# A change to a kernel

A Trainium2 kernel in raw Bass. Each change is traced through the code before it is run; then its result is given, and at the end why.

## The inputs

From the reference program:

~~~python
kernel_name = 'mk_vit_tower_cls_d1_tok_img768_r4_33856c'
~~~

The reference program's inputs, by name, type and shape:

~~~text
x: float32 [64, 224, 224, 3]
cls_tok: float32 [1, 1, 192]
L0_tok_W: float32 [3840, 192]
L0_tok_b: float32 [192]
L0_attn_ww1: float32 [2304, 192]
L0_attn_ww2: float32 [192, 768]
L0_attn_bb2: float32 [192]
L0_attn_sx1: float32 []
L0_attn_zx1: float32 []
L0_attn_sw1: float32 []
L0_attn_zw1: float32 []
L0_attn_sq: float32 []
L0_attn_zq: float32 []
L0_attn_sk: float32 []
L0_attn_zk: float32 []
L0_attn_sa: float32 []
L0_attn_za: float32 []
L0_attn_sv: float32 []
L0_attn_zv: float32 []
L0_attn_sx2: float32 []
L0_attn_zx2: float32 []
L0_attn_sw2: float32 []
L0_attn_zw2: float32 []
L0_ffn_w_in: float32 [1024, 192]
L0_ffn_g_in: float32 [192]
L0_ffn_w_out: float32 [192, 512]
L0_ffn_g_out: float32 [512]
~~~

## The kernel

This version passes the check below. Parts that the changes do not touch are left out, as marked.

~~~python
import concourse.bass as bass
from concourse import mybir
from contextlib import ExitStack
def vit_tower_kernel(nc, xt, w_tok, tok_b, cls_tok, w1t, w2t, bb2, quant, w_in_t, g_in, w_out_t, g_out,
                     h_res, x_int, z_row, out):
    fp32, bf16, i16, i32 = mybir.dt.float32, mybir.dt.bfloat16, mybir.dt.int16, mybir.dt.int32
    ALU = mybir.AluOpType
    ACT = mybir.ActivationFunctionType
    AX = mybir.AxisListType
    B, N, D = out.shape
    HEADS, DH = 12, 64
    INNER = HEADS * DH
    KH = D // 2
    TOK = [(0, 128), (128, N - 128)]
    R1 = N - 128
    GRID = 14
    KC = 6
    HB = B // 2
    HID = g_out.shape[0]
    PACK = 6
    LN_EPS, RMS_EPS, Q_EPS = 1e-5, 1e-6, 1e-5
    SX1, ZX1, SW1, ZW1, SQ, ZQ, SK, ZK, SA, ZA, SV, ZV, SX2, ZX2, SW2, ZW2 = range(16)
    ctx = ExitStack()
    with ctx:
        def sb(name, shape, dt):
            return ctx.enter_context(nc.sbuf_tensor(name, shape, dt))
        def sem(name):
            return ctx.enter_context(nc.semaphore(name))
        def wait(eng, s, value):
            if isinstance(value, int) and value <= 0:
                return
            eng.wait_ge(s, value)
        def wait_apart(eng, s, value):
            wait(eng, s, value)
            if not isinstance(value, int):
                eng.sem_inc(s_apart[eng.engine], 1)
        psum = ctx.enter_context(nc.psum_tensor("psum", [128, 8, 512], fp32))
        ident = sb("ident", [128, 128], bf16)
# ... lines 39 to 48 left out
        F_Q, F_K, F_V, F_EXP, F_O, F_Y = range(6)
# ... lines 50 to 54 left out
        NR, NF, ND = KC * 5 * D, 4 * KC * D, 4 * D
        NX, NH = PACK * KC * 128, 2 * PACK * D
        NI, XW = PACK * D // 2, 256
# ... lines 58 to 60 left out
        big = sb("big", [128, o_st + 3 * INNER], fp32)
# ... lines 62 to 79 left out
        woutb = sb("woutb", [128, 4, D], bf16)
# ... lines 81 to 89 left out
        HN, NZ = HEADS * N, 224
        ex = big[:, 0:6 * HN].rearrange("p (i t h n) -> p i t h n", i=3, t=2, h=HEADS)
        zb = big[:, 6 * HN:8 * HN].rearrange("p (i h n) -> p i h n", i=2, h=HEADS)
        o_pt, n_pt = 8 * HN, 2 * HEADS * (N + 1)
# ... lines 94 to 143 left out
        s_pb = sem("probs_quantised")
        s_ob = sem("heads_quantised")
        s_added = [sem(f"attention_added_{p}") for p in range(2)]
        s_t = {k: sem("ffn_" + k) for k in (
            "stats", "mean_var", "zc", "amax", "vareps", "x_rms", "step", "factors", "dequant", "xi",
            "xT_summed", "xT_read", "hid", "silu", "y", "square", "yg", "y_amax", "yms", "y_rms",
            "yi", "yT_summed", "yT_read", "o_summed", "o_ready")}
        s_t3 = [sem(f"ffn_in_{p}") for p in range(2)]
        s_t3b = [sem(f"ffn_residual_{p}") for p in range(2)]
        s_sq0 = sem("ffn_first_square")
        s_wq = sem("weights_quantised")
        s_wdeq4 = sem("weight_scales_laid_out")
        s_wz = sem("w1_lower_rows_zeroed")
        s_wsc = sem("ternary_scale_step")
        s_t3o = [sem(f"ffn_stored_{p}") for p in range(2)]
        block = ctx.enter_context(nc.Block())
        INSIDE, TOP, BOTTOM, LEFT, RIGHT = 4, 1, 7, 3, 5
        CORNERS = [(0, 2), (6, 8)]
        P_IN = GRID - 2
        N_PACKS = P_IN + 5
        LAST = P_IN + 4
        STORED = [PACK * LAST * 16 + 16 * 10, PACK * LAST * 16]
        CONST_STEPS = 24
        PEEL = P_IN - 2
        MIXED = (1, 4)
        def weight_of(cls, chunk):
            quadrants = [(2 * chunk + half) // 3 for half in range(2)]
            hy, hxs = quadrants[0] // 2, [q % 2 for q in quadrants]
            row, col = cls // 3, cls % 3
            by_row = int((row == 0 and hy == 0) or (row == 2 and hy == 1))
            if col == 2 and chunk in MIXED:
                return wmix[:, MIXED.index(chunk), by_row, :]
            by_col = int((col == 0 and 0 in hxs) or (col == 2 and 1 in hxs))
            return weff[:, 2 * by_row + by_col, chunk, :]
# ... lines 178 to 198 left out
        FOLDS = len(list(folds()))
        SLOTS = [[("qk", 0, 2), ("qk", 1, 2)],
# ... lines 201 to 205 left out
        def pair_base(b):
            return b - b % 2 + 2
        PIECES = [p for slot in SLOTS for p in slot]
        FIRST = [sum(len(slot) for slot in SLOTS[:u]) for u in range(6)]
        PER = {"qk": 6, "v": 4, "o": 3, "y": 1}
        NP = len(PIECES)
        def exists(b, d):
            return 0 <= b + d < B
        def bank_of(b, n):
            return 5 + (NP * (b + 2) + n) % 3
        def before(b, n):
            for m in range(NP * b + n - 1, -3 * NP, -1):
                kind, k, d = PIECES[m % NP]
                if bank_of(m // NP, m % NP) == bank_of(b, n) and exists(m // NP, d):
                    return kind, PER[kind] * (m // NP + d) + k + 1
            return None
        ORD = [0, 2, 1, 3]
        def images():
            return [(-1, 1), (0, 0)], [(B - 1, (B - 1) % 2), (B, B % 2)]
        U1 = 6
        def has_unit(b, u):
            d = u // U1
            return exists(b, d)
        NT = B * N // 128
        RT = B * N - NT * 128
        NPAIR = NT // 2 + 1
        LAGS = 7
        UNROLL = 4
        h_att = h_res.rearrange("b n d -> (b n) d")
        x_rows = x_int[0:B * N, :].rearrange("(b n) d -> b n d", b=B)
        out = out.rearrange("b n d -> (b n) d")
        tin = sb("tin", [128, 2, 2, D], fp32)
        tres = sb("tres", [128, 2, 2, D], fp32)
        st3 = sb("st3", [128, 2, 2, 6], fp32)
        mv3 = sb("mv3", [128, 2, 2, 2], fp32)
        zc = sb("zc", [128, 2, 2, D], fp32)
        zi3 = sb("zi3", [128, 2, 2, D], i16)
        zT3 = sb("zT3", [KH, 2, 2, 2, 128], bf16)
        xflat = xring[:, :, :].rearrange("p a b -> p (a b)")
        yg = xflat[:, 0:4 * HID].rearrange("p (a b c) -> p a b c", a=2, b=2)
        silu, yy = [xflat[:, 2 * k * HID:2 * (k + 1) * HID].rearrange("p (a b) -> p a b", a=2) for k in (2, 3)]
        ysq = sb("ysq", [128, HID], bf16)
        yi3 = sb("yi3", [128, 2, 2, HID], i16)
        yT3 = xflat[:, 8 * HID:8 * HID + 512].bitcast(bf16).rearrange("p (a c n) -> p a c n", a=2, c=4)
        oo = sb("oo", [128, 2, 2, D], fp32)
        pt = sb("pt", [128, 2, 8, 2, 2], fp32)
        wdeq4 = sb("wdeq4", [128, 2, 2], fp32)
        MS, RMS, MAX, T_, A127, INV, S_, F_ = range(8)
        def val(which, par, k, rows, n=None):
            return pt[0:rows, (par, 1 - par)[which], k, which, 0:n]
        def pair_of(t):
            def pair(lag):
                if not isinstance(t, int):
                    return 128, 2
                return (128, 2) if 0 <= t - lag < NPAIR - 1 else (RT, 1) if t - lag == NPAIR - 1 else None
            return pair
        def over_pairs(eng, step):
            first = (LAGS + 3) // 2 * 2
            for t in range(first):
                step(t, t % 2)
            whole = (NPAIR - 1 - first) // UNROLL * UNROLL
            with eng.Fori(0, whole // UNROLL) as i:
                for j in range(UNROLL):
                    step(UNROLL * i + first + j, j % 2)
            for t in range(first + whole, NPAIR + LAGS):
                step(t, t % 2)
        def pair_rows(dram, j, rows, n):
            return dram[bass.ds(j * 256, rows * n), :].rearrange("(a p) d -> p a d", p=rows)
        def loads_of(j, par):
            return 16 * ((j - par) // 2 + 1) if isinstance(j, int) else 8 * (j - par) + 16
        def over_images(eng, step):
            for b in range(-2, B + 4):
                step(b, b % 2, b % 3)
        def dst_rows(dram, y, x, half, along_x):
            t0 = 1 + y * GRID + x
            img = dram[half * HB:(half + 1) * HB, :, :]
            if along_x:
                return img[:, bass.ds(t0, 4), :]
            return img[:, t0:t0 + 3 * GRID + 1:GRID, :]
        @block.sync
        def _(sp):
            sp.dma_start(wraw[:, :, :, :], w_tok).then_inc(s_wraw, 16)
            sp.dma_start(sc[:, :], quant.partition_broadcast(128)).then_inc(s_quant, 16)
            for dst, src in ((tokb, tok_b), (bb2b, bb2), (ginb, g_in), (goutb, g_out)):
                sp.dma_start(dst[:, :], src.partition_broadcast(128)).then_inc(s_bias, 16)
            sp.dma_start(clsb[:, :], cls_tok.partition_broadcast(B)).then_inc(s_bias, 16)
            sp.wait_ge(s_stepp, 4)
            sp.dma_start(x_int[B * N:B * N + 16, :], vi[0:16, 0, 0, 0:XW].bitcast(bf16)).then_inc(s_xpad, 16)
            def load_pack(i, last=False):
                for s in range(2 if last else PACK):
                    wait_apart(sp, s_emb, PACK * i + s - PACK + 1)
                    sp.dma_start(xring[:, s, :], xt[bass.ds(PACK * i + s, 1), :, :]
                                 .rearrange("a p n -> p (a n)")).then_inc(s_x[s], 16)
            load_pack(0)
            with sp.Fori(1, P_IN) as i:
                load_pack(i)
            for i in range(P_IN, LAST):
                load_pack(i)
            load_pack(LAST, last=True)
            for p in range(2):
                sp.wait_ge(s_st1[p], STORED[p])
            sp.wait_ge(s_xpad, 16)
            def load_xT(image):
                sp.dma_start_transpose(xT[:, image // 2 % 2, :, image % 2, :], x_int[image * N:image * N + NT16, :])\
                  .then_inc(s_xT[image % 4], 16)
            def image_step(b, par, tri):
                if exists(b, 4):
                    wait_apart(sp, full["v"], 4 * (b + 1))
                    load_xT(b + 4)
                if has_unit(b, -U1):
                    wait_apart(sp, s_zinv, b)
                    wait_apart(sp, s_zb, 48 * (b - 1))
                    for g in range(3):
                        sp.dma_start(z_row[g, :, :], zinv[g:128:32, 0:N]).then_inc(s_zrow, 16)
                    wait_apart(sp, s_zrow, 48 * b)
                    wait_apart(sp, s_pi, 2 * b - 4)
                    for g in range(3):
                        sp.dma_start(zb[:, 1 - par, 4 * g:4 * g + 4, :].rearrange("p h n -> p (h n)"),
                                     z_row[g, :, :].rearrange("h n -> (h n)").partition_broadcast(128))\
                          .then_inc(s_zb, 16)
            for image in range(2):
                load_xT(image)
            over_images(sp, image_step)
            for p in range(2):
                sp.wait_ge(s_added[p], 32 * (B // 2))
            def pair_step(t, par):
                if at := pair_of(t)(0):
                    r, n = at
                    wait_apart(sp, s_t["zc"], t - 1)
                    sp.dma_start(tin[0:r, par, 0:n, :], pair_rows(h_att, t, r, n)).then_inc(s_t3[par], 16)
            over_pairs(sp, pair_step)
            for p in range(2):
                sp.wait_ge(s_t3o[p], loads_of(NPAIR - 1 - (NPAIR - 1 - p) % 2, p))
        @block.scalar
        def _(act):
            def store(par, y, x, half, s, along_x):
                for src, dram in ((hp, h_res), (xb, x_rows)):
                    act.dma_start(dst_rows(dram, y, x, half, along_x),
                                  src[:, par, s, :]).then_inc(s_st1[par], 16)
            def store_pack(i, par, y, x, along_x):
                act.wait_ge(s_xb, i + 1)
                act.wait_ge(s_hp, i + 1)
                for s in range(PACK):
                    g, half = s // 2, s % 2
                    if along_x:
                        store(par, y, x + 4 * g, half, s, True)
                    else:
                        store(par, y + 4 * g, x, half, s, False)
            def load_weight(n):
                w = (w1t, w2t, w_in_t, w_out_t)[n]
                wait(act, s_stage_free, n)
                act.dma_start(stage[0:w.shape[0], 0:w.shape[1]], w).then_inc(s_stage_in, 16)
# ... lines 358 to 376 left out
            def added(image, par):
                return 32 * ((image - par) // 2) if isinstance(image, int) else 16 * (image - par)
            def read_piece(b, par, n):
# ... lines 380 to 399 left out
                elif kind == "y":
                    if im > 1:
                        wait(act, s_added[ip], added(im, ip))
                    act.activation(att[:, ip, :, :], psum[:, bank, 0:2 * D].rearrange("p (t d) -> p t d", t=2),
                                   ACT.Copy, scale=factor[F_Y]).then_inc(evac[kind], 1)
                else:
                    if k == 0:
# ... lines 407 to 415 left out
            def image_step(b, par, tri):
                n = 0
                for u in range(U1):
                    U = U1 * b + u
# ... lines 420 to 431 left out
            def pair_step(t, par):
                pair, oth = pair_of(t), 1 - par
                if at := pair(2):
                    r, n = at
                    act.wait_ge(s_t["xT_summed"], t - 1)
                    act.activation(zT3[:, par, 0:n, :, 0:r], psum[0:KH, 4, :].bitcast(i16)[:, 0:512]
                                   .rearrange("p (a c n) -> p a c n", a=2, c=2)[:, 0:n, :, 0:r], ACT.Copy)\
                       .then_inc(s_t["xT_read"], 1)
                if at := pair(5):
                    r, n = at
                    act.wait_ge(s_t["yT_summed"], t - 4)
                    act.activation(yT3[:, 0:n, :, 0:r], psum[:, 5, :].bitcast(i16)
                                   .rearrange("p (a c n) -> p a c n", a=2, c=4)[:, 0:n, :, 0:r], ACT.Copy)\
                       .then_inc(s_t["yT_read"], 1)
                if at := pair(3):
                    r, n = at
                    for a in range(n):
                        act.wait_ge(s_t["hid"], 2 * (t - 3) + a + 1)
                        act.wait_ge(s_t["dequant"], t - 2)
                        wait(act, s_t["y"], 2 * (t - 4) + a + 1)
                        act.activation(silu[0:r, a, :], psum[0:r, 2 * a + 1, :], ACT.Silu,
                                       scale=pt[0:r, oth, F_, 0, a:a + 1]).then_inc(s_t["silu"], 1)
                if at := pair(4):
                    r, n = at
                    act.wait_ge(s_t["factors"], t)
                    wait(act, s_t["yT_summed"], t - 5)
                    for a in range(n):
                        ins = act.activation(yi3[0:r, par, a, :], yg[0:r, par, a, :], ACT.Copy,
                                             scale=pt[0:r, oth, S_, 1, a:a + 1])
                    ins.then_inc(s_t["yi"], 1)
                if at := pair(1):
                    r, n = at
                    act.wait_ge(s_t["factors"], t)
                    wait(act, s_t["xT_summed"], t - 2)
                    for a in range(n):
                        ins = act.activation(zi3[0:r, oth, a, :], zc[0:r, oth, a, :], ACT.Copy,
                                             scale=pt[0:r, oth, S_, 0, a:a + 1])
                    ins.then_inc(s_t["xi"], 1)
                if at := pair(3):
                    r, n = at
                    for a in range(n):
# ... lines 473 to 480 left out
                        if a == 0:
                            ins.then_inc(s_sq0, 1)
                    if n == 1:
                        act.wait_ge(s_sq0, t - 2)
                        act.sem_inc(s_t["square"], 1)
                    else:
                        ins.then_inc(s_t["square"], 1)
                if pair(4) or pair(6):
                    wait(act, s_t["o_ready"], min(t - 5, NPAIR) if isinstance(t, int) else t - 5)
                if at := pair(4):
                    r, n = at
                    act.dma_start(tres[0:r, par, 0:n, :], pair_rows(h_att, t - 4, r, n)).then_inc(s_t3b[par], 16)
                if at := pair(6):
                    r, n = at
                    act.dma_start(pair_rows(out, t - 6, r, n), oo[0:r, par, 0:n, :]).then_inc(s_t3o[par], 16)
            for p in range(2):
                act.wait_ge(s_added[p], 32 * (B // 2))
            over_pairs(act, pair_step)
        @block.gpsimd
        def _(pool):
            nc.gpsimd.memset(ident[:, :], 0.0).then_inc(s_stepp, 1)
            nc.gpsimd.memset(ones[:, :], 1.0).then_inc(s_stepp, 1)
            nc.gpsimd.memset(neg_half[:, :], -0.5).then_inc(s_stepp, 1)
# ... lines 504 to 508 left out
            for count, (dst, one, two) in enumerate(folds()):
                if two is None:
                    pool.wait_ge(s_weff0, 4)
                    nc.gpsimd.tensor_copy(dst, one).then_inc(s_weffe, 1)
                else:
                    nc.gpsimd.tensor_tensor(dst, one, two, ALU.add).then_inc(s_weffe, 1)
                pool.wait_ge(s_weffe, count + 1)
            pool.wait_ge(s_bias, 80)
            pool.wait_ge(s_step, CONST_STEPS)
            def pack_factors(i, par, k, s0, s1, r):
# ... lines 519 to 525 left out
                nc.gpsimd.tensor_scalar(rs[0:r, par, s0:s1], rstd[0:r, s0:s1], inv[0:r, SX1:SX1 + 1], None,
                                        ALU.mult).then_inc(s_rs, 1)
                if not isinstance(i, int) or i > 1:
                    wait_apart(pool, s_st1[par], 16 * PACK * (i - par))
# ... lines 530 to 539 left out
            def image_step(b, par, tri):
                if has_unit(b, -4 * U1):
                    wait_apart(pool, evac["y"], b - 3)
                    for t, (t0, r) in enumerate(TOK):
                        pool.dma_start(h_res[bass.ds(b - 4, 1), t0:t0 + r, :].rearrange("a n d -> (a n) d"),
                                       att[0:r, par, t, :], accum_op=ALU.add).then_inc(s_added[par], 16)
            over_images(pool, image_step)
            def pair_step(t, par):
                pair, oth, g = pair_of(t), 1 - par, nc.gpsimd
                if at := pair(4):
                    r, n = at
                    wait_apart(pool, s_t["square"], t - 3)
                    wait_apart(pool, s_t["factors"], t - 2)
                    g.tensor_scalar(val(1, par, MS, r, n), val(1, par, T_, r, n), 1.0 / HID, RMS_EPS,
                                    ALU.mult, ALU.add).then_inc(s_t["yms"], 1)
                    pool.wait_ge(s_t["yms"], t - 3)
                    g.tensor_tensor(val(1, par, RMS, r, n), val(1, par, MS, r, n), neg_half[0:r, 0:n], ALU.pow)\
                        .then_inc(s_t["y_rms"], 1)
                if at := pair(0):
                    r, n = at
                    wait_apart(pool, s_t["mean_var"], t + 1)
                    wait_apart(pool, s_t["factors"], t - 1)
                    g.tensor_scalar(val(0, par, MS, r, n), mv3[0:r, par, 0:n, 1], 1.0 + RMS_EPS,
                                    LN_EPS * RMS_EPS, ALU.mult, ALU.add).then_inc(s_t["vareps"], 1)
                    pool.wait_ge(s_t["vareps"], t + 1)
                    g.tensor_tensor(val(0, par, RMS, r, n), val(0, par, MS, r, n), neg_half[0:r, 0:n], ALU.pow)\
                        .then_inc(s_t["x_rms"], 1)
                if at := pair(3):
                    r, n = at
                    for a in range(n):
                        pool.wait_ge(s_t["y"], 2 * (t - 3) + a + 1)
                        if a == 0:
                            wait(pool, s_t["yi"], t - 4)
                        g.tensor_tensor(yg[0:r, oth, a, :], yy[0:r, a, :], goutb[0:r, :], ALU.mult)\
                            .then_inc(s_t["yg"], 1)
            over_pairs(pool, pair_step)
        @block.vector
        def _(dve):
# ... lines 578 to 585 left out
            def const(ins):
                ins.then_inc(s_step, 1)
                n[0] += 1
                dve.wait_ge(s_step, n[0])
# ... lines 590 to 594 left out
            def col(t, k):
                return t[:, k:k + 1]
# ... lines 597 to 616 left out
            def clip(dst, src, s, r, which):
                return v.tensor_scalar(dst, src, lo[0:r, which:which + 1], hi[0:r, which:which + 1],
                                       ALU.max, ALU.min)
            def slot_stats(k, s, par, r, tile=None):
                if tile is None:
                    v.tensor_copy(hb[0:r, par, s, :], clsb[0:r, :]).then_inc(s_h, 1)
                else:
                    dve.wait_ge(s_emb, tile + 1)
                    v.tensor_tensor(hb[0:r, par, s, :], psum[0:r, s, 0:D], tokb[0:r, :], ALU.add).then_inc(s_h, 1)
                dve.wait_ge(s_h, k + 1)
                v.bn_stats(st[0:r, s, :], hb[0:r, par, s, :]).then_inc(s_st, 1)
            def quantise(i, par, k, s0, s1, r):
                dve.wait_ge(s_rs, k + 1)
                for s in range(s0, s1):
                    ins = v.tensor_scalar(xi[0:r, s, :], hb[0:r, par, s, :], mv[0:r, par, s, 0:1],
                                          rs[0:r, par, s:s + 1], ALU.subtract, ALU.mult)
                ins.then_inc(s_xi, 1)
                dve.wait_ge(s_xi, k + 1)
                if not isinstance(i, int) or i > 1:
                    wait(dve, s_st1[par], 16 * PACK * (i - par))
                clip(xb[0:r, par, s0:s1, 0:D], xi[0:r, s0:s1, :], None, r, ZX1)
                clip(xb[0:r, par, s0:s1, D:XW], xi[0:r, s0:s1, 128:D], None, r, ZX1).then_inc(s_xb, 1)
            def pack_step(i, par):
                if not isinstance(i, int) or i > 1:
                    dve.wait_ge(s_hp, i - 1)
                for s in range(PACK):
                    slot_stats(PACK * i + s, s, par, 128, PACK * i + s)
                wait_apart(dve, s_st, PACK * (i + 1))
                for s in range(PACK):
                    ins = v.bn_aggr(mv[:, par, s, :], st[:, s, :])
                ins.then_inc(s_mv, 1)
                if not isinstance(i, int) or i > 0:
                    quantise(i - 1, 1 - par, i - 1, 0, PACK, 128)
# ... lines 650 to 654 left out
            def quantise_weight(n, rows, cols, dst, scale, low, high):
                v.tensor_scalar(stage_i[0:rows, 0:cols], stage[0:rows, 0:cols], scale, None, ALU.mult)\
                    .then_inc(s_stage_free, 1)
                dve.wait_ge(s_stage_free, n + 1)
                v.tensor_scalar(dst, stage_i[0:rows, 0:cols], low, high, ALU.max, ALU.min).then_inc(s_wq, 1)
            def ternary_sum(k, rows, cols):
                v.tensor_reduce(wsum[0:rows, k:k + 1], stage[0:rows, 0:cols], AX.X, ALU.add,
                                apply_absolute_value=True).then_inc(s_wsum, 1)
            def ternary_weight(n, k, rows, cols, dst):
                dve.wait_ge(s_wmean, k + 1)
                v.tensor_scalar(wdeq[:, k:k + 1], psum[:, 7, k:k + 1], 1.0 / (rows * cols), Q_EPS,
                                ALU.mult, ALU.max).then_inc(s_wsc, 1)
                dve.wait_ge(s_wsc, 2 * k + 1)
                v.reciprocal(wsc[:, k:k + 1], wdeq[:, k:k + 1]).then_inc(s_wsc, 1)
                dve.wait_ge(s_wsc, 2 * k + 2)
                quantise_weight(n, rows, cols, dst, wsc[0:rows, k:k + 1], -1.0, 1.0)
# ... lines 671 to 690 left out
            K = PACK * LAST
# ... lines 692 to 705 left out
            def image_step(b, par, tri):
                nxt = 1 - par
                def clip_probs(image, ip, t):
                    r = TOK[t][1]
                    dve.wait_ge(s_pi, 2 * image + t + 1)
                    wait(dve, full["o"], 3 * (image - 1))
                    clip(pT[0:r, ip, t, :, 0:N], pi[0:r, t, :, 0:N], None, r, ZA).then_inc(s_pb, 1)
                def normalise(image, ip, it, t):
                    r = TOK[t][1]
                    dve.wait_ge(s_zb, 48 * (image + 1))
                    dve.wait_ge(s_exp, U1 * (image + 1))
                    wait(dve, s_pb, 2 * image + t - 1)
                    v.tensor_tensor(pi[0:r, t, :, 0:N], ex[0:r, it, t, :, :], zb[0:r, ip, :, :],
                                    ALU.mult).then_inc(s_pi, 1)
                def clip_qk(half):
                    e = pair_base(b)
                    dve.wait_ge(evac["qk"], 6 * (b + 3))
                    wait(dve, s_scores, U1 * (e - 2))
                    clip(qkb[:, e // 2 % 2, 6 * half:6 * half + 6, :, 0:N].rearrange("p c i n -> p (c i) n"),
                         qki[:, :, :, :].rearrange("p c i n -> p (c i) n"), None,
                         128, (ZQ, ZK)[half]).then_inc(s_qkb, 1)
                if has_unit(b, -3 * U1):
                    clip_probs(b - 3, nxt, 1)
                if has_unit(b, -U1):
# ... lines 730 to 733 left out
                    wait(dve, s_zti, b - 1)
                    v.transpose(zt[:, :, :].rearrange("p a b -> p (a b)"), psum[:, 4, 0:NZ]).then_inc(s_zt, 1)
                    dve.wait_ge(s_zt, b)
                    wait(dve, s_zinv, b - 1)
# ... lines 738 to 753 left out
            for k in range(2):
                v.tensor_copy(wdeq4[:, k, :], wdeq[:, k:k + 1].to_broadcast([128, 2])).then_inc(s_wdeq4, 1)
            dve.wait_ge(s_wdeq4, 2)
            def pair_step(t, par):
                pair, oth = pair_of(t), 1 - par
                V = lambda k: pt[:, oth, k, :, :]
                step = s_t["step"]
                def factors(phase):
                    x, y = pair(1), pair(4)
                    if not x and not y:
                        return
                    if phase == 0:
                        if x:
                            dve.wait_ge(s_t["x_rms"], t)
                            dve.wait_ge(s_t["amax"], t)
                        if y:
                            dve.wait_ge(s_t["y_rms"], t - 3)
                            dve.wait_ge(s_t["y_amax"], t - 3)
                        v.tensor_tensor(V(T_), V(RMS), V(MAX), ALU.mult).then_inc(step, 1)
                    elif phase == 1:
                        dve.wait_ge(step, 3 * t - 2)
                        v.tensor_scalar(V(A127), V(T_), Q_EPS, 1.0 / 127.0, ALU.max, ALU.mult).then_inc(step, 1)
                    elif phase == 2:
                        dve.wait_ge(step, 3 * t - 1)
                        v.reciprocal(V(INV), V(A127)).then_inc(step, 1)
                    elif phase == 3:
                        dve.wait_ge(step, 3 * t)
                        v.tensor_tensor(V(S_), V(INV), V(RMS), ALU.mult).then_inc(s_t["factors"], 1)
                    else:
                        v.tensor_tensor(V(F_), V(A127), wdeq4[:, :, :], ALU.mult).then_inc(s_t["dequant"], 1)
                def centre(a):
                    if (at := pair(0)) and a < at[1]:
                        r, n = at
                        if a == 0:
                            dve.wait_ge(s_t["mean_var"], t + 1)
                            wait(dve, s_t["xi"], t - 1)
                        ins = v.scalar_tensor_tensor(zc[0:r, par, a, :], tin[0:r, par, a, :],
                                                     mv3[0:r, par, a, 0:1], ginb[0:r, :],
                                                     ALU.subtract, ALU.mult)
                        if a == n - 1:
                            ins.then_inc(s_t["zc"], 1)
                if at := pair(0):
                    r, n = at
                    dve.wait_ge(s_t3[par], loads_of(t, par))
                    for a in range(n):
                        ins = v.bn_stats(st3[0:r, par, a, :], tin[0:r, par, a, :])
                    ins.then_inc(s_t["stats"], 1)
                if at := pair(4):
                    rr, nn = at
# ... lines 803 to 805 left out
                if at := pair(0):
                    r, n = at
                    wait_apart(dve, s_t["stats"], t + 1)
                    for a in range(n):
                        ins = v.bn_aggr(mv3[0:r, par, a, :], st3[0:r, par, a, :])
                    ins.then_inc(s_t["mean_var"], 1)
                factors(0)
                centre(0)
# ... lines 814 to 816 left out
                if at := pair(0):
                    r, n = at
                    dve.wait_ge(s_t["zc"], t + 1)
                    v.tensor_reduce(val(0, par, MAX, r, n), zc[0:r, par, 0:n, :], AX.X, ALU.max,
                                    apply_absolute_value=True).then_inc(s_t["amax"], 1)
                factors(3)
                if at := pair(3):
                    rr, nn = at
                    for a in range(nn):
                        dve.wait_ge(s_t["silu"], 2 * (t - 3) + a + 1)
                        wait(dve, s_t["yg"], 2 * (t - 4) + a + 1)
                        if a == 0:
                            wait(dve, s_t["square"], t - 3)
                        v.scalar_tensor_tensor(yy[0:rr, a, :], psum[0:rr, 2 * a, :], pt[0:rr, oth, F_, 0, a:a + 1],
                                               silu[0:rr, a, :], ALU.mult, ALU.mult).then_inc(s_t["y"], 1)
                if at := pair(3):
                    dve.wait_ge(s_t["y"], 2 * (t - 3) + at[1])
                factors(4)
                if at := pair(5):
                    r, n = at
                    dve.wait_ge(s_t["o_summed"], t - 4)
                    dve.wait_ge(s_t["dequant"], t - 1)
                    dve.wait_ge(s_t3b[oth], loads_of(t - 5, oth))
                    if not isinstance(t, int) or t > 6:
                        dve.wait_ge(s_t3o[oth], loads_of(t - 7, oth))
                    for a in range(n):
                        ins = v.scalar_tensor_tensor(oo[0:r, oth, a, :], psum[0:r, 6, a * D:(a + 1) * D],
                                                     pt[0:r, par, F_, 1, a:a + 1], tres[0:r, oth, a, :],
                                                     ALU.mult, ALU.add)
                    ins.then_inc(s_t["o_ready"], 1)
            over_pairs(dve, pair_step)
        @block.tensor
        def _(pe):
            mm = nc.tensor.matmul
            def tile(s, cls, p0, r):
                for c in range(KC):
                    last = mm(psum[p0:p0 + r, s, 0:D], xring[:, s, c * 128 + p0:c * 128 + p0 + r],
                              weight_of(cls, c), start=(c == 0), stop=(c == KC - 1))
                return last
            def pack(i, cls):
                for s in range(PACK):
                    pe.wait_ge(s_x[s], 16 * (i + 1))
                    wait(pe, s_h, PACK * (i - 1) + s + 1)
                    tile(s, cls, 0, 128).then_inc(s_emb, 1)
# ... lines 861 to 873 left out
            for s, pair in enumerate(CORNERS):
                pe.wait_ge(s_x[s], 16 * N_PACKS)
                pe.wait_ge(s_h, PACK * (LAST - 1) + s + 1)
                for side, cls in enumerate(pair):
                    last = tile(s, cls, side * B, B)
                last.then_inc(s_emb, 1)
            pe.wait_ge(s_h, PACK * LAST + 3)
            pe.wait_ge(s_wq, 4)
            pe.wait_ge(s_pad, 1)
            pe.wait_ge(s_wz, 1)
            def part(b, kind, k):
                if kind == "qk":
                    ch = (6 * (b % 2) + k) * 128
                    return slice(0, 128), 2 * N, w1b[:, :, ch:ch + 128], xT[:, pair_base(b) // 2 % 2, :, :, 0:N]
                (t0, r), W, im = TOK[k // 2], INNER // 2, b + 1
                c0 = 2 * INNER + k % 2 * W
                return slice(0, r), W, xT[:, im // 2 % 2, :, im % 2, t0:t0 + r], w1b[:, :, c0:c0 + W]
            def projections(b, u):
# ... lines 892 to 897 left out
                for i, (bank, rows, n, left, right) in enumerate(pair):
                    if prior := before(b, FIRST[u] + i):
                        wait(pe, evac[prior[0]], prior[1])
                    for c in range(2):
                        last = mm(psum[rows, bank, 0:n], left[:, c], right[:, c], start=(c == 0), stop=(c == 1))
                    last.then_inc(full[kind], 1)
            def out_projection(b, n):
                kind, k, d = PIECES[n]
# ... lines 906 to 911 left out
                for t, (t0, r) in enumerate(TOK):
                    for c in range(6):
                        last = mm(psum[0:r, bank, t * D:(t + 1) * D], ob[:, c, t0:t0 + r], w2b[:, c, :],
                                  start=(c == 0), stop=(c == 5))
                last.then_inc(full[kind], 1)
            def weighted_values(b, tri, n):
                kind, k, d = PIECES[n]
# ... lines 919 to 925 left out
                for c in range(2):
                    for t, r in ((0, 128), (1, R1)):
                        for i in range(2):
                            head, j = 4 * k + 2 * c + i, 4 * k + ORD.index(2 * c + i)
                            last = mm(psum[i * DH:(i + 1) * DH, bank, c * N:(c + 1) * N],
                                      vb[0:r, (tri + d) % 3, t, head * DH:(head + 1) * DH],
                                      pT[0:r, im % 2, t, j, 0:N], start=(t == 0), stop=(t == 1))
                last.then_inc(full[kind], 1)
            def scores(b, par, u):
                if exists(b, 1 if u == 5 else 0):
# ... lines 936 to 941 left out
                    for i in range(4):
                        head, po = 4 * (w // 2) + i, (i % 2) * DH
                        c = head // 2
                        last = mm(psum[0:r, 2 * (w % 2) + i % 2, (i // 2) * N:(i // 2 + 1) * N],
                                  qk[po:po + DH, 6 + c, t0:t0 + r], qk[po:po + DH, c, 0:N],
                                  start=True, stop=True)
                    last.then_inc(s_scores, 1)
            def sums(b, tri, u):
                for w in ((u - 2) % U1, (u - 1) % U1) if has_unit(b, u - 1) else ():
                    image, it, t, r = ((b, tri) if u else (b - 1, (tri + 2) % 3)) + (w % 2, TOK[w % 2][1])
                    pe.wait_ge(s_exp, U1 * image + w + 1)
                    if w == 0:
                        wait(pe, s_zt, image)
                    for j in range(4):
                        last = mm(psum[32 * j:32 * j + 32, 4, 0:N], sa_hot[0:r, w // 2, :],
                                  ex[0:r, it, t, 4 * (w // 2) + j, :], start=(w == 0), stop=(w == 5))
                    if w == 5:
                        last.then_inc(s_zsum, 1)
            def image_step(b, par, tri):
                for u in range(U1):
                    if u < 5:
                        projections(b, u)
                    else:
                        out_projection(b, FIRST[u])
                    scores(b, par, u)
                    if u % 2 == 0:
                        sums(b, tri, u)
                    else:
                        weighted_values(b, tri, FIRST[u + 1] - 1 if u < 5 else NP - 1)
            over_images(pe, image_step)
            pe.wait_ge(evac["y"], B)
            def pair_step(t, par):
                pair, oth = pair_of(t), 1 - par
                if at := pair(3):
                    r, n = at
                    pe.wait_ge(s_t["xT_read"], t - 2)
                    for a in range(n):
                        wait(pe, s_t["y"], 2 * (t - 4) + a + 1)
                        for half in (1, 0):
                            for c in range(2):
                                last = mm(psum[0:r, 2 * a + half, :], zT3[:, oth, a, c, 0:r],
                                          winb[:, c, half * HID:(half + 1) * HID],
                                          start=(c == 0), stop=(c == 1))
                        last.then_inc(s_t["hid"], 1)
                if at := pair(2):
                    r, n = at
                    pe.wait_ge(s_t["xi"], t - 1)
                    wait(pe, s_t["xT_read"], t - 2)
                    dst = psum[0:KH, 4, :].bitcast(bf16)[:, 0:512].rearrange("p (a c n) -> p a c n", a=2, c=2)
                    for a in range(n):
                        for c in range(2):
                            last = nc.tensor.transpose(dst[:, a, c, 0:r], zi3[0:r, par, a, c * KH:(c + 1) * KH].bitcast(bf16),
                                                       ident[0:r, 0:r])
                    last.then_inc(s_t["xT_summed"], 1)
                if at := pair(5):
                    r, n = at
                    pe.wait_ge(s_t["yi"], t - 4)
                    wait(pe, s_t["yT_read"], t - 5)
                    dst = psum[:, 5, :].bitcast(bf16).rearrange("p (a c n) -> p a c n", a=2, c=4)
                    for a in range(n):
                        for c in range(4):
                            last = nc.tensor.transpose(dst[:, a, c, 0:r], yi3[0:r, oth, a, c * 128:(c + 1) * 128].bitcast(bf16),
                                                       ident[0:r, 0:r])
                    last.then_inc(s_t["yT_summed"], 1)
                if at := pair(5):
                    r, n = at
                    pe.wait_ge(s_t["yT_read"], t - 4)
                    wait(pe, s_t["o_ready"], t - 5)
                    for a in range(n):
                        for c in range(4):
                            last = mm(psum[0:r, 6, a * D:(a + 1) * D], yT3[:, a, c, 0:r], woutb[:, c, :],
                                      start=(c == 0), stop=(c == 3))
                    last.then_inc(s_t["o_summed"], 1)
            over_pairs(pe, pair_step)
def kernel(**inputs):
    import numpy as np
    import concourse.bacc as bacc
    from concourse.bass_utils import run_bass_kernel_spmd
    x = np.asarray(inputs["x"])
    B, IMG, _, C = x.shape
    P, G = 16, 14
    D = inputs["L0_tok_W"].shape[1]
    v = x.reshape(B, G, 2, P // 2, G, 2, P // 2, C).transpose(0, 1, 4, 2, 5, 3, 6, 7).reshape(B, G, G, 768)
    h = B // 2
    def along_x(y):
        return v[:, y, 1:13].reshape(2, h, 3, 4, 768).transpose(2, 0, 1, 3, 4).reshape(6, 128, 768)
    def along_y(c):
        return v[:, 1:13, c].reshape(2, h, 3, 4, 768).transpose(2, 0, 1, 3, 4).reshape(6, 128, 768)
    tiles = [along_x(y) for y in range(1, 13)] + [along_x(0), along_x(13), along_y(0), along_y(13)]
    tiles += [np.stack([v[:, y, 0], v[:, y, 13]]).reshape(1, 128, 768) for y in (0, 13)]
    xt = np.concatenate(tiles).reshape(98, 128, 6, 128).transpose(0, 3, 2, 1).reshape(98, 128, 768)
    w = np.asarray(inputs["L0_tok_W"]).reshape(2, P // 2, 2, P // 2, 5, C, D).transpose(0, 2, 1, 3, 5, 4, 6)
    w = w.reshape(6, 128, 5, D).transpose(1, 0, 2, 3)
    def halves(a, p):
        n, k = a.shape
        return a.T.reshape(k // p, p, n).transpose(1, 0, 2).reshape(p, k // p * n)
    w1 = np.asarray(inputs["L0_attn_ww1"]).T
    w1t = np.concatenate([w1[0:128], np.concatenate([w1[128:192], w1[128:192]])], axis=1)
    names = ["sx1", "zx1", "sw1", "zw1", "sq", "zq", "sk", "zk", "sa", "za", "sv", "zv", "sx2", "zx2", "sw2", "zw2"]
    arrays = {
        "xt": xt, "w_tok": w, "tok_b": inputs["L0_tok_b"], "cls_tok": np.asarray(inputs["cls_tok"]).reshape(D),
        "w1t": w1t, "w2t": halves(np.asarray(inputs["L0_attn_ww2"]), 128),
        "bb2": inputs["L0_attn_bb2"],
        "quant": np.stack([np.asarray(inputs["L0_attn_" + n]).reshape(()) for n in names]),
        "w_in_t": halves(np.asarray(inputs["L0_ffn_w_in"]), 96), "g_in": inputs["L0_ffn_g_in"],
        "w_out_t": halves(np.asarray(inputs["L0_ffn_w_out"]), 128), "g_out": inputs["L0_ffn_g_out"],
    }
    arrays = {k: np.ascontiguousarray(a) for k, a in arrays.items()}
    nc = bacc.Bacc("TRN2", target_bir_lowering=False, num_devices=1)
    aps = [nc.dram_tensor(k, a.shape, mybir.dt.from_np(a.dtype), kind="ExternalInput").ap()
           for k, a in arrays.items()]
    N = G * G + 1
    h_res = nc.dram_tensor("h_res", (B, N, D), mybir.dt.float32, kind="Internal").ap()
    x_int = nc.dram_tensor("x_int", (B * N + 16, 256), mybir.dt.bfloat16, kind="Internal").ap()
    z_row = nc.dram_tensor("z_row", (3, 4, N), mybir.dt.float32, kind="Internal").ap()
    out = nc.dram_tensor("out", (B, N, D), mybir.dt.float32, kind="ExternalOutput").ap()
    vit_tower_kernel(nc, *aps, h_res, x_int, z_row, out)
    r = run_bass_kernel_spmd(nc, [arrays], core_ids=[0])
    return r.results[0]["out"]
~~~

## The check

Each version is built for the chip and then run in the instruction-level simulator with its race detector on. The run must end, and the outputs must be finite and agree with the reference within bounds. A version can fail by a data race, a semaphore race, a deadlock, NaN or inf, wrong values, a read of memory that it has not written, or a refusal by the build. The simulator fills memory that was never written with NaN and refuses most reads of bytes that still belong to an earlier tile.

## Change 1, to the kernel above

~~~diff
--- before.py
+++ after.py
@@ -147,9 +147,10 @@
         s_t = {k: sem("ffn_" + k) for k in (
             "stats", "mean_var", "zc", "amax", "vareps", "x_rms", "step", "factors", "dequant", "xi",
             "xT_summed", "xT_read", "hid", "silu", "y", "square", "yg", "y_amax", "yms", "y_rms",
-            "yi", "yT_summed", "yT_read", "o_summed", "o_ready")}
+            "yi", "yT_read", "o_summed", "o_ready")}
         s_t3 = [sem(f"ffn_in_{p}") for p in range(2)]
         s_t3b = [sem(f"ffn_residual_{p}") for p in range(2)]
+        s_ym = [sem(f"ffn_y_turned_{p}") for p in range(2)]
         s_sq0 = sem("ffn_first_square")
         s_wq = sem("weights_quantised")
         s_wdeq4 = sem("weight_scales_laid_out")
@@ -229,7 +230,7 @@
         NT = B * N // 128
         RT = B * N - NT * 128
         NPAIR = NT // 2 + 1
-        LAGS = 7
+        LAGS = 8
         UNROLL = 4
         h_att = h_res.rearrange("b n d -> (b n) d")
         x_rows = x_int[0:B * N, :].rearrange("(b n) d -> b n d", b=B)
@@ -240,6 +241,7 @@
         mv3 = sb("mv3", [128, 2, 2, 2], fp32)
         zc = sb("zc", [128, 2, 2, D], fp32)
         zi3 = sb("zi3", [128, 2, 2, D], i16)
+        yTi = big[:, o_pt + n_pt:o_pt + n_pt + 1024].bitcast(i16).rearrange("p (i k n) -> p i k n", i=2, k=8)
         zT3 = sb("zT3", [KH, 2, 2, 2, 128], bf16)
         xflat = xring[:, :, :].rearrange("p a b -> p (a b)")
         yg = xflat[:, 0:4 * HID].rearrange("p (a b c) -> p a b c", a=2, b=2)
@@ -329,10 +331,18 @@
             for p in range(2):
                 sp.wait_ge(s_added[p], 32 * (B // 2))
             def pair_step(t, par):
-                if at := pair_of(t)(0):
-                    r, n = at
-                    wait_apart(sp, s_t["zc"], t - 1)
-                    sp.dma_start(tin[0:r, par, 0:n, :], pair_rows(h_att, t, r, n)).then_inc(s_t3[par], 16)
+                pair, oth = pair_of(t), 1 - par
+                if at := pair(-1):
+                    r, n = at
+                    wait_apart(sp, s_t["zc"], t)
+                    sp.dma_start(tin[0:r, oth, 0:n, :], pair_rows(h_att, t + 1, r, n)).then_inc(s_t3[oth], 16)
+                if at := pair(4):
+                    r, n = at
+                    wait_apart(sp, s_t["yi"], t - 3)
+                    wait_apart(sp, s_t["yT_read"], t - 5)
+                    sp.dma_start_transpose(yTi[:, par, 0:4 * n, 0:r], yi3[0:r, par, 0:n, :].rearrange("p a h -> p (a h)"))\
+                      .then_inc(s_ym[par], 16)
+            sp.dma_start(tin[:, 0, :, :], pair_rows(h_att, 0, 128, 2)).then_inc(s_t3[0], 16)
             over_pairs(sp, pair_step)
             for p in range(2):
                 sp.wait_ge(s_t3o[p], loads_of(NPAIR - 1 - (NPAIR - 1 - p) % 2, p))
@@ -437,12 +447,6 @@
                     act.activation(zT3[:, par, 0:n, :, 0:r], psum[0:KH, 4, :].bitcast(i16)[:, 0:512]
                                    .rearrange("p (a c n) -> p a c n", a=2, c=2)[:, 0:n, :, 0:r], ACT.Copy)\
                        .then_inc(s_t["xT_read"], 1)
-                if at := pair(5):
-                    r, n = at
-                    act.wait_ge(s_t["yT_summed"], t - 4)
-                    act.activation(yT3[:, 0:n, :, 0:r], psum[:, 5, :].bitcast(i16)
-                                   .rearrange("p (a c n) -> p a c n", a=2, c=4)[:, 0:n, :, 0:r], ACT.Copy)\
-                       .then_inc(s_t["yT_read"], 1)
                 if at := pair(3):
                     r, n = at
                     for a in range(n):
@@ -454,7 +458,8 @@
                 if at := pair(4):
                     r, n = at
                     act.wait_ge(s_t["factors"], t)
-                    wait(act, s_t["yT_summed"], t - 5)
+                    if not isinstance(t, int) or t > 5:
+                        act.wait_ge(s_ym[par], loads_of(t - 6, par))
                     for a in range(n):
                         ins = act.activation(yi3[0:r, par, a, :], yg[0:r, par, a, :], ACT.Copy,
                                              scale=pt[0:r, oth, S_, 1, a:a + 1])
@@ -485,14 +490,14 @@
                         act.sem_inc(s_t["square"], 1)
                     else:
                         ins.then_inc(s_t["square"], 1)
-                if pair(4) or pair(6):
-                    wait(act, s_t["o_ready"], min(t - 5, NPAIR) if isinstance(t, int) else t - 5)
-                if at := pair(4):
-                    r, n = at
-                    act.dma_start(tres[0:r, par, 0:n, :], pair_rows(h_att, t - 4, r, n)).then_inc(s_t3b[par], 16)
-                if at := pair(6):
-                    r, n = at
-                    act.dma_start(pair_rows(out, t - 6, r, n), oo[0:r, par, 0:n, :]).then_inc(s_t3o[par], 16)
+                if pair(5) or pair(7):
+                    wait(act, s_t["o_ready"], min(t - 6, NPAIR) if isinstance(t, int) else t - 6)
+                if at := pair(5):
+                    r, n = at
+                    act.dma_start(tres[0:r, oth, 0:n, :], pair_rows(h_att, t - 5, r, n)).then_inc(s_t3b[oth], 16)
+                if at := pair(7):
+                    r, n = at
+                    act.dma_start(pair_rows(out, t - 7, r, n), oo[0:r, oth, 0:n, :]).then_inc(s_t3o[oth], 16)
             for p in range(2):
                 act.wait_ge(s_added[p], 32 * (B // 2))
             over_pairs(act, pair_step)
@@ -780,7 +785,8 @@
                         dve.wait_ge(step, 3 * t)
                         v.tensor_tensor(V(S_), V(INV), V(RMS), ALU.mult).then_inc(s_t["factors"], 1)
                     else:
-                        v.tensor_tensor(V(F_), V(A127), wdeq4[:, :, :], ALU.mult).then_inc(s_t["dequant"], 1)
+                        v.scalar_tensor_tensor(V(F_), V(A127), 1.0, wdeq4[:, :, :], ALU.mult, ALU.mult)\
+                            .then_inc(s_t["dequant"], 1)
                 def centre(a):
                     if (at := pair(0)) and a < at[1]:
                         r, n = at
@@ -792,6 +798,12 @@
                                                      ALU.subtract, ALU.mult)
                         if a == n - 1:
                             ins.then_inc(s_t["zc"], 1)
+                if at := pair(6):
+                    r, n = at
+                    dve.wait_ge(s_ym[par], loads_of(t - 6, par))
+                    wait(dve, s_t["o_summed"], t - 6)
+                    v.tensor_copy(yT3[:, 0:n, :, 0:r], yTi[:, par, 0:4 * n, 0:r]
+                                  .rearrange("p (a c) n -> p a c n", c=4)).then_inc(s_t["yT_read"], 1)
                 if at := pair(0):
                     r, n = at
                     dve.wait_ge(s_t3[par], loads_of(t, par))
@@ -820,6 +832,18 @@
                     v.tensor_reduce(val(0, par, MAX, r, n), zc[0:r, par, 0:n, :], AX.X, ALU.max,
                                     apply_absolute_value=True).then_inc(s_t["amax"], 1)
                 factors(3)
+                if at := pair(6):
+                    r, n = at
+                    dve.wait_ge(s_t["o_summed"], t - 5)
+                    dve.wait_ge(s_t["dequant"], t - 2)
+                    dve.wait_ge(s_t3b[par], loads_of(t - 6, par))
+                    if not isinstance(t, int) or t > 7:
+                        dve.wait_ge(s_t3o[par], loads_of(t - 8, par))
+                    for a in range(n):
+                        ins = v.scalar_tensor_tensor(oo[0:r, par, a, :], psum[0:r, 6, a * D:(a + 1) * D],
+                                                     pt[0:r, oth, F_, 1, a:a + 1], tres[0:r, par, a, :],
+                                                     ALU.mult, ALU.add)
+                    ins.then_inc(s_t["o_ready"], 1)
                 if at := pair(3):
                     rr, nn = at
                     for a in range(nn):
@@ -831,19 +855,9 @@
                                                silu[0:rr, a, :], ALU.mult, ALU.mult).then_inc(s_t["y"], 1)
                 if at := pair(3):
                     dve.wait_ge(s_t["y"], 2 * (t - 3) + at[1])
+                if pair(4):
+                    wait(dve, s_t["o_ready"], t - 5)
                 factors(4)
-                if at := pair(5):
-                    r, n = at
-                    dve.wait_ge(s_t["o_summed"], t - 4)
-                    dve.wait_ge(s_t["dequant"], t - 1)
-                    dve.wait_ge(s_t3b[oth], loads_of(t - 5, oth))
-                    if not isinstance(t, int) or t > 6:
-                        dve.wait_ge(s_t3o[oth], loads_of(t - 7, oth))
-                    for a in range(n):
-                        ins = v.scalar_tensor_tensor(oo[0:r, oth, a, :], psum[0:r, 6, a * D:(a + 1) * D],
-                                                     pt[0:r, par, F_, 1, a:a + 1], tres[0:r, oth, a, :],
-                                                     ALU.mult, ALU.add)
-                    ins.then_inc(s_t["o_ready"], 1)
             over_pairs(dve, pair_step)
         @block.tensor
         def _(pe):
@@ -972,6 +986,15 @@
             pe.wait_ge(evac["y"], B)
             def pair_step(t, par):
                 pair, oth = pair_of(t), 1 - par
+                if at := pair(6):
+                    r, n = at
+                    pe.wait_ge(s_t["yT_read"], t - 5)
+                    wait(pe, s_t["o_ready"], t - 6)
+                    for a in range(n):
+                        for c in range(4):
+                            last = mm(psum[0:r, 6, a * D:(a + 1) * D], yT3[:, a, c, 0:r], woutb[:, c, :],
+                                      start=(c == 0), stop=(c == 3))
+                    last.then_inc(s_t["o_summed"], 1)
                 if at := pair(3):
                     r, n = at
                     pe.wait_ge(s_t["xT_read"], t - 2)
@@ -993,25 +1016,6 @@
                             last = nc.tensor.transpose(dst[:, a, c, 0:r], zi3[0:r, par, a, c * KH:(c + 1) * KH].bitcast(bf16),
                                                        ident[0:r, 0:r])
                     last.then_inc(s_t["xT_summed"], 1)
-                if at := pair(5):
-                    r, n = at
-                    pe.wait_ge(s_t["yi"], t - 4)
-                    wait(pe, s_t["yT_read"], t - 5)
-                    dst = psum[:, 5, :].bitcast(bf16).rearrange("p (a c n) -> p a c n", a=2, c=4)
-                    for a in range(n):
-                        for c in range(4):
-                            last = nc.tensor.transpose(dst[:, a, c, 0:r], yi3[0:r, oth, a, c * 128:(c + 1) * 128].bitcast(bf16),
-                                                       ident[0:r, 0:r])
-                    last.then_inc(s_t["yT_summed"], 1)
-                if at := pair(5):
-                    r, n = at
-                    pe.wait_ge(s_t["yT_read"], t - 4)
-                    wait(pe, s_t["o_ready"], t - 5)
-                    for a in range(n):
-                        for c in range(4):
-                            last = mm(psum[0:r, 6, a * D:(a + 1) * D], yT3[:, a, c, 0:r], woutb[:, c, :],
-                                      start=(c == 0), stop=(c == 3))
-                    last.then_inc(s_t["o_summed"], 1)
             over_pairs(pe, pair_step)
 def kernel(**inputs):
     import numpy as np
~~~

### Trace

1. The diff, in order.
- Semaphores: `yT_summed` removed, `s_ym[2]` added. `LAGS` 7 to 8.
- `yTi`: i16 view of `big` at `o_pt + n_pt`, 1024 fp32 words, shape [128, 2, 8, 128].
- SP: `tin` load moves one step earlier (lag -1), pair 0 is loaded up front; a DMA transpose `yi3` to `yTi` at lag 4.
- ACT: copy of PSUM bank 5 to `yT3` removed; the `yi` guard becomes `s_ym`; `tres` load lag 4 to 5, `out` store lag 6 to 7.
- DVE: `dequant` instruction changed; `yTi` to `yT3` copy at lag 6; `oo` work moved to lag 6, before the `y` work; `o_ready` wait before `factors(4)`.
- PE: transposes into bank 5 removed; bank 6 matmuls at lag 6, first in the step.

2. Sizes. The host code gives h = 32, so B = 64, N = 197, D = 192. B*N = 12608, NT = 98, RT = 64, NPAIR = 50. Pairs 0..48 are (128, 2), pair 49 is (64, 1). `first` = 11//2*2 = 10, `whole` = 39//4*4 = 36, so the loop runs t = 10..45 and the tail 46..57. In the loop lag -1 reaches pair 46 and lag 8 reaches pair 2; all are whole. The last store, pair 49, is at t = 56. In range.

3. `yTi` geometry. 8*12*197 = 18912 and n_pt = 4752, so it starts at word 23664, byte 94656 = 32*2958. 1024 words make 2048 i16 = 2*8*128. `big` ends at `o_st + 3*INNER`; `o_st` is left out, so the end and the former tenant are unprinted. Can the first write race with attention? It follows `yi` >= 1, which follows ACT, DVE `factors`, pool `yg` and PE `hid`; PE had waited `evac["y"]` for B, and SP itself waited `s_added`. Every attention engine stream is behind it. Whether an FFN operand such as `winb` lives there is in left-out lines; no printed FFN tensor does.

4. Is the transpose legal? Issued from SP, destination SBUF, 2-byte elements, rows 128 or 64 (multiples of 16), no compute. The Trainium skill's DMA page asks these, and 32-byte SBUF alignment, naming bf16 and fp16 as the 2-byte types; i16 has the same width, but acceptance by the builder is a residual doubt. Source [128, 1024] gives [128, 8, 128]; tail [64, 512] gives [128, 4, 64]. This is the block form `load_xT` uses: 256 columns into 2 blocks. That page warns that two transposing streams corrupt each other: all transposes here are on SP, one stream.

5. `tin`. Before the loop pair 0 goes to slot 0. t=0: pair 1 to slot 1, no wait. t=1: `zc` >= 1, pair 2 to slot 0. At t, `zc` >= t means pair t-1, the old content of `oth`, is centred. t=48 loads pair 49 (64, 1) to slot 1; t=49 gives None. DVE waits `loads_of(t, par)`: t=2 gives 32, the second load on `s_t3[0]`. One load per semaphore is in flight, since the next needs the `zc` that follows the wait.

6. `yi3` and `s_ym`. ACT at t writes `yi3[par]` for pair t-4; old content is pair t-6. t=4, 5 skip; t=6 waits 16, t=8 waits 32. SP at t waits `yi` >= t-3 (pair t-4 written) and `yT_read` >= t-5 (pair t-6 read out of `yTi[par]`). Can different increments meet a wait on `s_ym`? The DMA of pair j+2 follows both ACT's wait (through `yi`) and DVE's wait (through `yT_read`) for pair j. No.

7. `yT3`. DVE at t waits `s_ym` for pair t-6 and `o_summed` >= t-6, so PE has finished pair t-7. t=6: 16 and 0; t=20: pair 14, 128 and 14; t=55: pair 49, 400 and 49. The i16 to bf16 copy is SBUF to SBUF, [128, n, 4, r] on both sides. PE waits `yT_read` >= t-5, the count after pair t-6. Ordered both ways.

8. Bank 6. PE waits `o_ready` >= t-6, pair t-7 evacuated; DVE waits `o_summed` >= t-5. No engine pair overlaps on the bank. Bank 5 has no printed FFN user now.

9. `tres` and `oo`. ACT at t waits `o_ready` >= t-6, then loads pair t-5 to `tres[oth]` (old pair t-7) and stores pair t-7 from `oo[oth]`. DVE at t reads `tres[par]`, pair t-6, `loads_of(t-6, par)`; t=6 gives 16, issued at ACT t=5. `oo[par]` last held pair t-8, stored at ACT t-1: t=8 waits 16 on `s_t3o[0]`. At t=56 ACT waits min(50, 50), which pair 49 at DVE t=55 supplies. SP's last waits are 400 on each, 25 stores each.

10. The scale `F_`. The y factor of pair t-6 is made at step t-2 in slot `oth`, the same parity at t. It is read at t, then `factors(4)` of step t overwrites it. Is that read done? `wait(dve, s_t["o_ready"], t - 5)` counts pair t-6 and closes it. `dequant` >= t-2 covers the producer; counts run without gaps over t = 1..53, and t=55 needs 53. The new form computes A127*1.0*wdeq4, the same value.

11. Orders lost with the removed waits: who keeps DVE from overwriting `S_` before ACT's `yi` read? At step t, slot `oth` was read for pair t-6 at ACT t-2. The wait on `s_ym` at the head of DVE step t includes SP's wait on that `yi`. First case t=6, last t=53. The x half: `centre` at t-1 waited `xi` >= t-2, pair t-3; after t=49, `y_rms` leads through pool's `square` wait to later ACT work. Closed.

12. Cycle test at a middle t. DVE's head needs SP t-2 and PE t-1. PE's head needs that DVE head and DVE t-1. DVE's `oo` needs PE's head of t and ACT t-1. ACT `silu` needs PE of t; ACT `yi` needs `factors(3)` of DVE t, issued before DVE waits for `silu`. SP at t loads pair t+1 before it waits for `yi` of t, so DVE t+1 is not starved. SP's `yT_read` >= t-5 comes from DVE's head of t. Tail: at t=53 SP needs `yi` 50 and `yT_read` 48, both reachable. No cycle.

13. Weighing. The left-out parts of `pair_step` (square, y_amax, middle factors) are not altered. The riskiest new accesses are the DMA transpose into `yTi`, closed by `yT_read` >= t-5 and `s_ym`, and the later read of `F_`, closed by the `o_ready` wait. What remains is the unprinted tenancy of `big` and the i16 operand of an SBUF-to-SBUF transpose. The forecast is a pass.

Verdict before the run: it passes the check (chance of passing: 82 in 100).

### Result

The version passed the check.

## Why change 1 passed

A near version failed with a data race:

~~~text
RaceCondition: Single-core race (core 0)
WRITE(pt) without proper synchronization with prior op READ(pt) which is DVE instruction #2021, but this WRITE is only synchronized with DVE instructions through #2019.
Prior Instruction I-9336 : DVE TensorScalarPtr wait:S[ffn_stored_1]>=368 out=[dt.float32@oo_set+384:[[768, 128], [1, 192]]] in=[dt.float32@psum_set+3072:[[4096, 128], [1, 192]], dt.float32@pt_set+30:[[64, 128], [1, 1]], dt.float32@tres_set+384:[[768, 128], [1, 192]]] op0=AluOpType.mult reverse0=False op1=AluOpType.add reverse1=False apply_transpose=False is_tensor_scalar_addr=False is_scalar_tensor_tensor=True is_tensor_tensor_scan=False negate_second_output=False 
[cut]
~~~

From that version to this one:

~~~diff
--- before.py
+++ after.py
@@ -856,4 +856,6 @@
                 if at := pair(3):
                     dve.wait_ge(s_t["y"], 2 * (t - 3) + at[1])
+                if pair(4):
+                    wait(dve, s_t["o_ready"], t - 5)
                 factors(4)
             over_pairs(dve, pair_step)
~~~

The weakest place is the y half of `F_` in `pt`. DVE reads `pt[0:r, oth, F_, 1, a:a + 1]` for pair t-6, and `factors(4)` of the same step rewrites `V(F_)` in that slot. The line that keeps this right is `wait(dve, s_t["o_ready"], t - 5)`.

The near version lacks only this line and its `if pair(4):`. The read named in its message decodes as follows:
- `pt_set+30` is 7*4 + 2: slot 0, `F_`, which 1, a = 0.
- `ffn_stored_1]>=368` is `loads_of(45, 1)`, so t = 53 and the pair is 47.

The message is cut before the writer. The code leaves `factors(4)` of t = 53: no other printed line writes `F_`, and `factors` returns at once in every later step.

In steps with a pair(3), DVE waits for its own later `y` work before `factors(4)`, and that wait covers the earlier read. At t = 53, pair(3) would be 50 and does not exist, while pair(4) is 49, so `factors(4)` still writes. The added wait asks for `o_ready` >= 48, the count that pair 47 supplies.

The deciding rule comes from the message: the checker wants a DVE write synchronised with an earlier DVE read of the same bytes, and issue order alone does not satisfy it. The kernel before change 1 read `F_` after `factors(4)`, from the other slot, and waits in the next step preceded its overwrite.

The trace in hindsight. The forecast was right. Step 10 decided it: it asks whether the `F_` read is done before `factors(4)` and names the `o_ready` wait that the near version lacks. It does not single out t = 53, the one step where the `y` wait is absent and the new wait is indispensable. Recounted: NPAIR 50, tail 46..57, `yTi` from word 23664, `dequant` 53, `s_ym` 400. The pass settles, for the build and simulator, the doubts of steps 3 and 4, which rested on left-out lines or unknown acceptance: the tenancy of `yTi` in `big` and the i16 SBUF-to-SBUF transpose. It settles neither for the chip, which was not run.

To carry over. When a software-pipelined read moves ahead of a same-engine overwrite of its slot, check the tail steps where a neighbouring stage has ended: a wait inside that stage's `if` may have been the only one ordering the two.
